# Graph attention over edges sorted by source block, with layer normalisation

A Trainium2 kernel in raw Bass, and a series of changes to it. Each change is traced through the code, then its result is given.

The edges are sorted in six groups, and group g is ranked and sorted while the batches of earlier groups are processed. PE, ACT and DVE each walk the same `PLAN` through `follow`, which places sort pieces between calls of `tiles(m, mm, sorts)` and, after group 0, passes the units into those calls. Pool gathers the key and value rows of each batch (`U = 5` tiles of 128 edges) from `kv_dram` into one of `R = 12` slots of `kv`, with one semaphore of `s_kv` per slot. For each batch DVE multiplies, reduces and clips the scores, ACT takes the exponential, DVE weighs the values, PE sums them through a one-hot matmul, and DVE adds the result into `acc`. Counting semaphores order all of it: `s_sorted` releases a group to Pool, and `s_wv` and `s_res` hold Pool back until earlier batches are used.

## The inputs

The reference program's inputs, by name, type and shape:

~~~text
x: float32 [6250, 96]
src: int32 [106250]
dst: int32 [106250]
L0_gnn_qW: float32 [96, 96]
L0_gnn_kW: float32 [96, 96]
L0_gnn_vW: float32 [96, 96]
~~~

## The kernel

This version passes the check below. Parts that the changes do not touch are left out, as marked.

~~~python
import concourse.bass as bass
from concourse import mybir
from contextlib import ExitStack
def gnn(nc, x, src, dst, qW, kW, vW, out):
    f32, i32, u16 = mybir.dt.float32, mybir.dt.int32, mybir.dt.uint16
    f16, bf16 = mybir.dt.float16, mybir.dt.bfloat16
    ALU = mybir.AluOpType
    ACT = mybir.ActivationFunctionType
    AX = mybir.AxisListType
    P = 128
    N, D = x.shape
    E = src.shape[0]
    HEADS = 4
    DH = D // HEADS
    NB = (N + P - 1) // P
    LASTB = N - (NB - 1) * P
    EP, EC = 125, E // 125
    assert EP * EC == E
    RW = D + HEADS
    U = 5
    R = 12
    SU = 10
    KD = 4
    L = 2
    LS = (4, 6, 8, 8, 8)
    Y = 10
    GC = [140, 110, 130, 160, 160, 150]
    G = len(GC)
    assert sum(GC) == EC and all(c % SU == 0 for c in GC)
    PAD = NB * (P - 1)
    TS, GT, left = [], [], 0
    for g, c in enumerate(GC):
        held = EP * c + left
        TS.append((EP * c + min(left, PAD) + PAD) // P)
        if g < G - 1:
            GT.append((held - PAD) // P // U * U)
            left = held - P * GT[g]
        else:
            alone = -(-(held // P) // U) * U
    PAIRS = -(-NB // 2)
    assert PAIRS % U == 0
    MT = 2 * PAIRS
    GT.append(MT + alone)
    XC = PAD // P + U
    GW = [t + XC for t in GT[:-1]] + GT[-1:]
    NCH = -(-max(TS) // P)
    IW = P * NCH + 1
    assert XC <= min(GT) and max(GW) <= 3 * P and NCH <= 4
    H = SU
    GK = [c // H for c in GC]
    ROUNDS = [[(k, min(k + 10, K)) for k in range(0, K, 10)] for K in GK]
    TV0 = [sum(len(r) for r in ROUNDS[:g]) for g in range(G + 1)]
    KMAX = max(GK)
    C0 = [sum(GC[:g]) for g in range(G + 1)]
    V0 = [c // SU for c in C0]
    B0 = [sum(GT[:g]) // U for g in range(G + 1)]
    T0 = [b * U for b in B0]
    NT, NBT = T0[G], B0[G]
    NG = NBT - PAIRS // U
    MB = B0[G - 1]
    CMAX, TMAX = max(GC), max(TS)
    assert TMAX + 1 <= 512 and P * TMAX < 1 << 16 and IW >= max(GW)
    PC = 7
    NPC = NB // PC
    assert NPC * PC == NB
    PLAN = []
    def gathered(n):
        if n >= MB + MT // U:
            return n - PAIRS // U
        return n if n < MB else MB + (n - MB) // 2
    def last_use(k):
        if k < MB:
            return k
        return MB + 2 * (k - MB) + 1 if k < MB + PAIRS // U else k + PAIRS // U
    def plan_iters(m, count, units=()):
        units = list(units) + [()] * (count - len(units))
        PLAN.append(("iters", m, 0, units))
        return m + count
    def plan_last(m):
        PLAN.append(("iters", m, 0, [()] * (NBT + 2 - m)))
    def shares(count, parts):
        return [count * k // parts for k in range(parts + 1)]
    def plan():
        def rank(g):
            return ([f"mark{i}" for i in range(4)] + [f"tally{r}" for r in range(len(ROUNDS[g]))]
                    + ["pair0", "pair1", "pair2", "pay", "count", "base0", "base1", "bounds"]
                    + [f"sel{i}" for i in range(7)] + ["table", "tree", "own"])
        between = {"mark3": (("lift", 0), ("lift", 1), ("project", 0)),
                   f"tally{len(ROUNDS[0]) - 1}": (("lift", 2),), "count": (("project", 1),),
                   "bounds": (("lift", 3), ("project", 2), ("lift", 4), ("project", 3)),
                   "table": (("lift", 5), ("project", 4), ("lift", 6), ("project", 5), ("project", 6))}
        for name in rank(0):
            PLAN.append(("piece", name, 0))
            for piece, i in between.get(name, ()):
                PLAN.append(("piece", piece, i))
        PLAN.append(("sort", 0, V0[0], V0[1]))
        for name in ("choose", "lower", "differ", "turn", "choice", "pick"):
            PLAN.append(("piece", name, 0))
        m = -L
        for g in range(1, G):
            end = B0[g] - LS[g - 1]
            count = end - m - 2
            names = rank(g) + ["choose"]
            units = V0[g + 1] - V0[g] + 1
            ranked = round(count * (105 * GC[g] + 12000) / (365 * GC[g] + 12000))
            at = shares(len(names), ranked)
            for k in range(ranked):
                m = plan_iters(m, 1)
                for name in names[at[k]:at[k + 1]]:
                    PLAN.append(("piece", name, g))
            at = shares(units, count - ranked)
            PLAN.append(("iters", m, g, [tuple(range(V0[g] + a, V0[g] + b)) for a, b in zip(at, at[1:])]))
            PLAN.append(("piece", "lower", g))
            m = plan_iters(m + count - ranked, 1)
            for name in ("differ", "turn", "choice"):
                PLAN.append(("piece", name, g))
            m = plan_iters(m, 1)
            PLAN.append(("piece", "pick", g))
            assert m == end
        plan_last(m)
    plan()
    kv_dram = nc.dram_tensor("kv_table", [NB * P, 2 * D], f32).ap()
    with ExitStack() as ctx:
        def sb(name, shape, dt):
            return ctx.enter_context(nc.sbuf_tensor(name, shape, dt))
        def pb(name, shape, dt):
            return ctx.enter_context(nc.psum_tensor(name, shape, dt))
        def sem(name):
            return ctx.enter_context(nc.semaphore(name))
        iota_i = sb("iota_i", [P, IW], i32)
        iota_f = sb("iota_f", [P, IW], f32)
        iota_s = sb("iota_s", [P, P, SU], f16)
        pos_h = sb("pos_h", [EP, GC[0]], f16)
        iota_u = sb("iota_u", [P, NB], u16)
        part_i = sb("part_i", [P, 1], i32)
        part_f = sb("part_f", [P, 1], f32)
        ident_f = sb("ident_f", [P, P], f32)
# ... lines 138 to 150 left out
        acc = sb("acc", [P, NB, RW], f32)
        src_i = sb("src_i", [EP, EC], i32)
        dst_i = sb("dst_i", [EP, EC], i32)
        tmp_i = sb("tmp_i", [EP, CMAX], i32)
        bin_u = sb("bin_u", [EP, CMAX], u16)
        held = sb("held", [EP, 3, CMAX], f16)
        pos_t = sb("pos_t", [EP, EC], f32)
        rank_u = sb("rank_u", [EP, CMAX], u16)
        same_u = sb("same_u", [EP, CMAX], u16)
        steps_m = sb("steps_m", [P, max(NB * CMAX, 2 * NPC * PC * D)], f16)
        place_m = sb("place_m", [EP, max(14 * CMAX, 6 * P * SU)], u16)
        kst_m = sb("kst_m", [EP, NB * (KMAX + 2)], f16)
        kb_m = sb("kb_m", [EP, NB * (KMAX + 2)], u16)
        cnt_f = sb("cnt_f", [EP, NB], f32)
        cnt = sb("cnt", [EP, NB], f16)
        step_i = sb("step_i", [EP, NB], i32)
        step_lo = sb("step_lo", [EP, NB], i32)
        need_i = sb("need_i", [P, NB], i32)
# ... lines 169 to 194 left out
        LW = P * SU
        held_b = ps_b_m[0:EP, :].bitcast(f16)[:, 0:3 * CMAX].rearrange("p (i c) -> p i c", i=3)
        def payload(g):
            return [(held_b if g else held)[:, i, 0:GC[g]] for i in range(3)]
# ... lines 199 to 235 left out
        CH = PC * D
# ... lines 237 to 240 left out
        def end_bufs(memory, first):
            return [memory[:, i * CH:(i + 1) * CH].rearrange("p (b d) -> p b d", d=D)
                    for i in range(first, first + NPC)]
        xe = end_bufs(steps_m[:, 0:2 * NPC * CH].bitcast(f32), 0)
        yout = end_bufs(kv_m, 0)
        PARTS = [(0, 1), (1, 3), (3, 5), (5, NPC)]
        HALF = 4
# ... lines 248 to 295 left out
        s_zero = sem("s_zero")
        s_cum = sem("s_cum")
        s_sorted = sem("s_sorted")
        s_acc0 = sem("s_acc0")
        s_kv = [sem(f"s_kv{i}") for i in range(R)]
        s_oneT = sem("s_oneT")
        s_one = sem("s_one")
# ... lines 303 to 321 left out
        s_out = sem("s_out")
        s_past = sem("s_past")
        def wait(eng, s, v):
            if not (isinstance(v, int) and v <= 0):
                eng.wait_ge(s, v)
        def follow(eng, tiles, unit, pieces):
            for what in PLAN:
                if what[0] == "piece":
                    if what[1] in pieces:
                        pieces[what[1]](what[2])
                elif what[0] == "sort":
                    sort_stretch(eng, unit, *what[1:4])
                elif what[0] == "iters":
                    _, m0, g, units = what
                    for k, vs in enumerate(units):
                        late = eng is nc.tensor
                        sorts = [(g, v - late, (v - late) % 2) for v in vs if V0[g] <= v - late < V0[g + 1]]
                        tiles(m0 + k, (m0 + k) % R, sorts if unit else ())
        def sort_stretch(eng, unit, g, v0, v1):
            if not unit:
                return
            a = min(v1, v0 + 2)
            b = a + max(0, v1 - 1 - a) // 2 * 2
            for v in range(v0, a):
                unit(g, v, v % 2)
            if b > a:
                with eng.Fori(a, b - 1, 2) as i:
                    for k in range(2):
                        unit(g, i + k, (a + k) % 2)
            for v in range(b, v1):
                unit(g, v, v % 2)
        def sums_of(g):
            return (ps_a, ps_b) if g == 0 else (ps_a[:, 0:256], ps_a[:, 256:512])
        def there(n):
            return 0 <= n < NBT
        def blocks_of(engine, n):
            return nc.values_load_multi_w_load_instructions(
                blk_s[0:1, bass.ds(n * U, U)], engines=[engine], min_val=0, max_val=NB - 1,
                skip_runtime_bounds_check_because="clamped when the table is made")[1]
        block = ctx.enter_context(nc.Block())
        @block.sync
        def _(sp):
            def load_x(i, to, slot_sem):
                n = PC if i < NPC - 1 else PC - 1
                sp.dma_start(to[:, 0:n, :],
                             x[i * PC * P:(i * PC + n) * P, :].rearrange("(b p) d -> p b d", p=P)).then_inc(slot_sem, 16)
            src_rows = src.rearrange("(p c) -> p c", c=EC)
            sp.dma_start(src_i[:, 0:GC[0]], src_rows[:, 0:GC[0]]).then_inc(s_src[0], 16)
            load_x(0, xc[:, 0], s_x[0])
            for i, w in enumerate((qW, kW, vW)):
                sp.dma_start(w_all[:, i * D:(i + 1) * D], w).then_inc(s_w, 16)
            load_x(1, xc[:, 1], s_x[1])
            sp.dma_start(dst_i[:, :], dst.rearrange("(p c) -> p c", c=EC)).then_inc(s_dst, 16)
# ... lines 375 to 401 left out
        def _(pool):
# ... lines 403 to 411 left out
            def copy_q(i):
                pool.wait_ge(s_prjc, PC * (i + 1))
                nc.gpsimd.tensor_copy(qt[:, i * PC:(i + 1) * PC, :], stg[:, i % 3, :, 0:D]).then_inc(s_qi, 1)
# ... lines 415 to 421 left out
            for g in range(G):
                pool.wait_ge(s_sorted, g + 1)
                for n in range(B0[g], B0[g + 1] if g < G - 1 else NG):
                    nm = n % R
                    if n >= R:
                        pool.wait_ge(s_wv, last_use(n - R) + 1)
                    if Y <= n < MB:
                        pool.wait_ge(s_res, last_use(n - Y) + 1)
                    pool.sem_inc(s_past, 1)
                    for u in range(U):
                        nc.gpsimd.indirect_dma_start(
                            kv[:, nm, u, :], None, kv_dram,
                            bass.IndirectOffsetOnAxis(ap=dst_s[:, n * U + u:n * U + u + 1], axis=0)
                        ).then_inc(s_kv[nm], 16)
            pool.wait_ge(s_bin, V0[G])
            for i in range(NPC):
# ... lines 438 to 443 left out
        def _(pe):
            def transpose_x(i):
                pe.wait_ge(s_x[i % 4], 16 * (i // 4 + 1))
                if i == 0:
                    pe.wait_ge(s_const, 1)
                if i == NPC - 1:
                    pe.wait_ge(s_xl, 16)
                for h, (a, b) in enumerate(((0, 4), (4, PC))):
                    wait(pe, s_xtc, 2 * i + h - 1)
                    for j in range(a, b):
                        xb = xlast[:, :] if i * PC + j == NB - 1 else xc[:, i % 4, j, :]
                        last = nc.tensor.transpose(ps_q[h][0:D, (j - a) * P:(j - a + 1) * P], xb, ident_f[:, :])
                    last.then_inc(s_xt, 1)
            def project(i):
                for j in range(PC):
                    b = i * PC + j
                    if j == 0 or j == 4:
                        pe.wait_ge(s_xtc, 2 * i + 1 + (j == 4))
                    if j == 0 and i == 0:
                        pe.wait_ge(s_w, 48)
                    wait(pe, s_prjc, b - 3)
                    nc.tensor.matmul(ps_p[b % 4][:, 0:3 * D], xT[i % 2][:, j, :], w_all[:, :],
                                     start=True, stop=True).then_inc(s_prj, 1)
            def tally(g, r):
                C, K = GC[g], GK[g]
# ... lines 469 to 479 left out
                last.then_inc(s_tally, 1)
            def count(g):
                pe.wait_ge(s_cnt, g + 1)
                nc.tensor.matmul(ps_a[:, 0:NB], tri_h[0:EP, :], cnt[:, :], start=True, stop=True)
                nc.tensor.matmul(ps_a[:, 64:64 + NB], ones_h[0:EP, :], cnt[:, :],
                                 start=True, stop=True).then_inc(s_pre, 1)
            def table(g):
                w = GW[g] if g < G - 1 else alone
                pe.wait_ge(s_after, g + 1)
                nc.tensor.matmul(ps_a[:, 0:w], weigh_h[0:NB, :], wafter[:, 0:w], start=True, stop=g == 0)
                if g:
                    nc.tensor.matmul(ps_a[:, 0:XC], ones_h[0:1, :], over_b[0:1, :], start=False, stop=True)
                for k in range(NCH):
                    for i in range(2):
                        last = nc.tensor.matmul(ps_a[:, 480 + 2 * k:482 + 2 * k], after[:, k * P + i:(k + 1) * P + i],
                                                coef[:, 2 * i:2 * i + 2], start=i == 0, stop=i == 1)
                last.then_inc(s_tab, 1)
            def turn(g):
                if g:
                    pe.wait_ge(s_choose, g + 1)
                    pe.wait_ge(s_part, g)
                for i, ps in enumerate((ps_a, ps_b)):
                    pe.wait_ge(s_dif, 2 * g + i + 1)
                    if g and i == 0:
                        pe.wait_ge(s_cum, 2 * g + 2)
                    for k in range(NCH):
                        to = ps[:, k * P:(k + 1) * P]
                        last = nc.tensor.matmul(to, dif[:, i, k * P:(k + 1) * P], ident_h[:, :],
                                                start=True, stop=g == 0)
                        if g:
                            last = nc.tensor.matmul(to, goes_on[:, k * P:(k + 1) * P], part[:, i, :],
                                                    start=False, stop=True)
                    last.then_inc(s_turn, 1)
            def pick(g):
                w, parts = GW[g], [(k, min(P, TS[g] - k * P)) for k in range(-(-TS[g] // P))]
                pe.wait_ge(s_choose, g + 1)
                for i, ps in enumerate((ps_a, ps_b)):
                    pe.wait_ge(s_turned, 2 * g + i + 1)
                    for k, n in parts:
                        last = nc.tensor.matmul(ps[:, 0:w], turned[0:n, i, k, :], choice[0:n, k, 0:w],
                                                start=k == 0, stop=g == 0 and k == len(parts) - 1)
                    if g:
                        at = 0 if g < G - 1 else MT
                        last = nc.tensor.matmul(ps[:, at:at + XC], ident_h[:, :], over[:, i, :], start=False, stop=True)
                    if g < G - 1:
# ... lines 525 to 528 left out
            def unit(g, v, vm):
                w = TS[g] + 1
                first = isinstance(v, int) and v == V0[g]
                last = isinstance(v, int) and v == V0[g + 1] - 1
                if first:
                    pe.wait_ge(s_blk, g + 1)
                pe.wait_ge(s_theta, v + 1)
                for to, lhs, s_made in zip(sums_of(g), (lhs_a, lhs_b), (s_lhs_a, s_lhs)):
                    pe.wait_ge(s_made, v + 1)
                    for j in range(SU):
                        steps = theta_d[:, vm, :, j] if g == 0 and j < KD else theta[:, vm, j, 0:w]
                        mm = nc.tensor.matmul(to[:, 0:w], lhs[:, vm, :, j], steps,
                                              start=first and j == 0 and (g == 0 or lhs is lhs_a),
                                              stop=last and j == SU - 1 and (g == 0 or lhs is lhs_b))
                    if last and lhs is lhs_a:
                        mm.then_inc(s_half, 1)
                mm.then_inc(s_bin, 1)
            def tiles(m, mm, sorts):
                n, nm = m + 1, (mm + 1) % R
                if there(n):
                    blks = blocks_of(mybir.EngineType.PE, n)
                    if isinstance(n, int) and n == 0:
                        pe.wait_ge(s_qi, NPC)
                    pe.wait_ge(s_oneT, n + 1)
                    wait(pe, s_prod, n - 1)
                    for u in range(U):
                        last = nc.tensor.matmul(ps_q[nm % 2][:, u * D:(u + 1) * D],
                                                onehT[:, nm % 2, u * P:(u + 1) * P],
                                                qt[:, bass.ds(blks[u], 1), :].rearrange("p a d -> p (a d)"),
                                                start=True, stop=True)
                    last.then_inc(s_q, 1)
                n, nm = m - 1, (mm - 1) % R
                if there(n):
                    pe.wait_ge(s_wv, n + 1)
                    pe.wait_ge(s_onf, n + 1)
                    wait(pe, s_acc, U * (n - 1))
                    for u in range(U):
                        final = isinstance(n, int) and n == NBT - 1
                        to = ps_last[u][:, 0:RW] if final else ps_r[nm % 2][:, u * RW:(u + 1) * RW]
                        last = nc.tensor.matmul(to, oneh[:, nm % 2, u, :], wv[:, nm % 2, u, :],
                                                start=True, stop=True)
                        if final:
                            last.then_inc(s_last, 1)
                    if not final:
                        last.then_inc(s_res, 1)
                n, nm = m + 2, (mm + 2) % R
                if there(n):
                    pe.wait_ge(s_one, n + 1)
                    wait(pe, s_oneT, n - 1)
                    for u in range(U):
                        last = nc.tensor.transpose(ps_t[nm % 2][:, u * P // 2:(u + 1) * P // 2].bitcast(bf16),
                                                   ohb[:, nm % 4, :, u], ident_bf[:, :])
                    last.then_inc(s_ot, 1)
                for sort in sorts:
                    unit(*sort)
# ... lines 584 to 586 left out
        def _(act):
# ... lines 588 to 592 left out
            def copy_xt(i):
                for h, (a, b) in enumerate(((0, 4), (4, PC))):
                    act.wait_ge(s_xt, 2 * i + h + 1)
                    wait(act, s_prj, (i - 2) * PC + b)
                    nc.scalar.activation(xT[i % 2][:, a:b, :].rearrange("p b n -> p (b n)"),
                                         ps_q[h][0:D, 0:(b - a) * P], ACT.Copy).then_inc(s_xtc, 1)
            def project(i):
                if i >= 3:
                    act.wait_ge(s_qi, i - 2)
                    act.wait_ge(s_kvst[i % 3], 16 * (i // 3))
                for j in range(PC):
                    b = i * PC + j
                    act.wait_ge(s_prj, b + 1)
                    nc.scalar.activation(stg[:, i % 3, j, :], ps_p[b % 4][:, 0:3 * D],
                                         ACT.Copy).then_inc(s_prjc, 1)
# ... lines 608 to 620 left out
            def tally(g, r):
                K = GK[g]
                a, b = ROUNDS[g][r]
                if r == 0:
                    wait(act, s_pos, g)
                act.wait_ge(s_tally, TV0[g] + r + 1)
                kst = kst_m[:, 0:NB * (K + 2)].rearrange("p (b k) -> p b k", b=NB)
                nc.scalar.activation(kst[:, :, 2 + a:2 + b],
                                     (ps_a, ps_b)[r % 2][0:EP, 0:NB * (b - a)].rearrange("p (b k) -> p b k", b=NB),
                                     ACT.Copy).then_inc(s_tev, 1)
            def lower(g):
                w = TS[g] + 1
                sums = sums_of(g)
                act.wait_ge(s_half, g + 1)
                wait(act, s_sorted, g)
                if g:
                    act.wait_ge(s_bin, V0[g + 1])
                nc.scalar.activation(cum_a[:, 0:w], sums[0][:, 0:w], ACT.Copy).then_inc(s_cum, 1)
                act.wait_ge(s_bin, V0[g + 1])
                nc.scalar.activation(cum_b[:, 0:w], sums[1][:, 0:w], ACT.Copy).then_inc(s_cum, 1)
            def turn(g):
                wait(act, s_pick, 2 * g)
                for i, ps in enumerate((ps_a, ps_b)):
                    act.wait_ge(s_turn, 2 * g + i + 1)
                    nc.scalar.activation(turned[:, i, :, :], ps[:, 0:P * NCH].rearrange("p (k n) -> p k n", n=P),
                                         ACT.Copy).then_inc(s_turned, 1)
            def tiles(m, mm, sorts):
                if sorts:
                    unit(*sorts[0], halves=(0,))
                n, nm = m, mm
                if there(n):
                    act.wait_ge(s_clip, n + 1)
                    nc.scalar.activation(wv[:, nm % 2, :, D:RW],
                                         clipped[:, nm % 2, :].rearrange("p (u h) -> p u h", h=HEADS),
                                         ACT.Exp).then_inc(s_exp, 1)
                n, nm = m + 2, (mm + 2) % R
                if there(n):
                    wait(act, s_q, n - 1)
                    act.wait_ge(s_ot, n + 1)
                    nc.scalar.activation(onehT[:, nm % 2, :], ps_t[nm % 2][:, 0:U * P // 2].bitcast(bf16),
                                         ACT.Copy).then_inc(s_oneT, 1)
                n, nm = m + 1, (mm + 1) % R
                if there(n):
                    wait(act, s_res, n - 1)
                    act.wait_ge(s_one, n + 1)
                    nc.scalar.activation(oneh[:, nm % 2, :, :], ohb[:, nm % 4, :, :].rearrange("p n u -> p u n"),
                                         ACT.Copy).then_inc(s_onf, 1)
                if sorts:
                    unit(*sorts[0], halves=(1,))
                for sort in sorts[1:]:
                    unit(*sort)
            follow(act, tiles, unit, {"lift": copy_xt, "project": project, "lower": lower, "turn": turn,
                                      **{f"tally{r}": lambda g, r=r: tally(g, r) for r in range(max(len(r) for r in ROUNDS))}})
            act.wait_ge(s_wv, NBT)
            def root(j):
                a, b = PARTS[j][0] * PC, PARTS[j][1] * PC
                act.wait_ge(s_var, j + 1)
                nc.scalar.activation(std[:, a:b], var[:, a:b], ACT.Sqrt).then_inc(s_std, 1)
# ... lines 679 to 690 left out
        def _(dve):
            own = [0]
            def link(ins):
                own[0] += 1
                ins.then_inc(s_own, 1)
                dve.wait_ge(s_own, own[0])
# ... lines 697 to 711 left out
            def group_views(g):
                C, K = GC[g], GK[g]
                return (C, steps_m[0:EP, 0:NB * C].rearrange("p (b c) -> p b c", b=NB),
                        place_m[:, 0:14 * C].rearrange("p (b c) -> p b c", c=C),
                        kst_m[:, 0:NB * (K + 2)].rearrange("p (b k) -> p b k", b=NB),
                        kb_m[:, 0:NB * (K + 2)].rearrange("p (b k) -> p b k", b=NB))
            def mark(g, i):
# ... lines 719 to 730 left out
                if i == 3:
                    last.then_inc(s_mark, 1)
            def pay(g):
                C, c0, c1 = GC[g], C0[g], C0[g + 1]
                s, d, t = src_i[:, c0:c1], dst_i[:, c0:c1], tmp_i[:, 0:C]
# ... lines 736 to 747 left out
            def pair(g, i):
                C, K = GC[g], GK[g]
                if i == 0:
                    link(nc.vector.tensor_scalar(rank_u[:, 0:K], bin_u[:, 0:K], 0.0, None, ALU.mult))
                for d in range(1 + 3 * i, 4 + 3 * i):
                    to = rank_u if d == 1 else same_u
                    link(nc.vector.tensor_tensor(to[:, d * K:C], bin_u[:, d * K:C], bin_u[:, 0:C - d * K],
                                                 ALU.is_equal))
                    if d > 1:
                        link(nc.vector.tensor_tensor(rank_u[:, d * K:C], rank_u[:, d * K:C], same_u[:, d * K:C],
                                                     ALU.add))
            def count(g):
                K = GK[g]
# ... lines 761 to 786 left out
                link(nc.vector.tensor_tensor(kst[:, :, 0], step_i[:, :], step_lo[:, :], ALU.subtract))
            def bounds(g):
                tend, wend, bits = ends[:, 0, :], ends[:, 2, :], ends[:, 3, :]
                link(nc.vector.tensor_scalar(whole_i[:, :], rest_i[:, :], 7, None, ALU.logical_shift_right))
# ... lines 791 to 816 left out
            def table(g):
# ... lines 818 to 821 left out
                else:
                    nc.vector.tensor_copy(blk_s[0:1, T0[g] + MT:NT], ps_a[0:1, 0:alone])
                    nc.vector.tensor_scalar(in_turns(blk_s[0:1, T0[g]:T0[g] + MT]), by_half(iota_f[0:1, 0:MT]),
                                            float(NB - 1), None, ALU.min)
                if g < G - 1:
# ... lines 827 to 833 left out
                if g == 0:
                    nc.vector.tensor_scalar(extra[:, :], wlast, float(-GT[g]), None, ALU.add)
                elif g < G - 1:
                    nc.vector.scalar_tensor_tensor(extra[:, :], wlast, float(-GT[g]), extra[:, :], ALU.add, ALU.add)
                nc.vector.tensor_scalar(whose[:, :], to[:, :, 1], float(-P * 8), None, ALU.add).then_inc(s_blk, 1)
                dve.wait_ge(s_blk, g + 1)
            def in_turns(a):
                return a.rearrange("p (q h r) -> p q h r", h=2, r=U)
            def by_half(a):
                return a.rearrange("p (q r h) -> p q h r", h=2, r=U)
            def choose(g):
                for k in range(-(-TS[g] // P)):
                    w, at = (GW[g], 0) if g < G - 1 else (alone, MT)
                    nc.vector.tensor_scalar(choice[:, k, at:at + w], iota_f[:, 0:w], where[:, k:k + 1], None,
                                            ALU.is_equal)
                    if g == G - 1:
                        nc.vector.tensor_scalar(in_turns(choice[:, k, 0:MT]), by_half(iota_f[:, 0:MT]),
                                                whose[:, k:k + 1], None, ALU.is_equal)
                    else:
# ... lines 853 to 857 left out
            def base(g, i):
                K = GK[g]
                n = 4 if K > 20 else 2
                for q in range(n * i // 2, n * (i + 1) // 2):
                    b0, b1 = NB * q // n, NB * (q + 1) // n
                    a, b = b0 * (K + 2), b1 * (K + 2)
                    link(nc.vector.tensor_tensor_scan(kb_m[:, a:b], kst_m[:, a:b], kst_m[:, a:b],
                                                      0.0 if b0 == 0 else endp[0:EP, b0 - 1:b0], ALU.add, ALU.max))
            def select(g, i):
                C, steps, pl, _, kb = group_views(g)
                K, n = GK[g], NB // 7
                bs = slice(n * i, n * (i + 1))
                to = pl[:, 0:n, :] if i == 0 else pl[:, n:2 * n, :]
                link(nc.vector.tensor_tensor(to.rearrange("p b (j k) -> p b j k", k=K),
                                             steps[:, bs, :].rearrange("p b (j k) -> p b j k", k=K),
                                             kb[:, bs, 1:K + 1].unsqueeze(2).to_broadcast([EP, n, H, K]), ALU.mult))
                if i:
                    link(nc.vector.tensor_tensor(pl[:, 0:n, :], pl[:, 0:n, :], pl[:, n:2 * n, :], ALU.add))
            def tree(g):
                C, _, pl, _, _ = group_views(g)
                for n, h in ((7, 3), (4, 2), (2, 1)):
                    link(nc.vector.tensor_tensor(pl[:, 0:h, :], pl[:, 0:h, :], pl[:, n - h:n, :], ALU.add))
            def own_position(g):
                C, _, pl, _, _ = group_views(g)
                c0, c1 = C0[g], C0[g + 1]
                t, s = tmp_i[:, 0:C], src_i[:, c0:c1]
                link(nc.vector.tensor_tensor(t, pl[:, 0, :], rank_u[:, 0:C], ALU.add))
                link(nc.vector.scalar_tensor_tensor(s, t, P - 1, flip[:, 0:C], ALU.bitwise_and, ALU.bitwise_xor))
                link(nc.vector.tensor_copy(held[:, 2, 0:C], s))
                if g:
                    words = [a.rearrange("p (i c) -> p i c", i=3)[:, :, 0:C // 2]
                             for a in (ps_b_m[0:EP, 0:3 * CMAX // 2].bitcast(i32),
                                       held[:, :, :].rearrange("p i c -> p (i c)").bitcast(i32))]
                    nc.vector.tensor_scalar(words[0], words[1], 0, None, ALU.bitwise_or)
                link(nc.vector.tensor_scalar(t, t, 7, None, ALU.logical_shift_right))
                if g == 0:
                    link(nc.vector.tensor_scalar(pos_h[:, :], t, 0.5, None, ALU.add))
                nc.vector.tensor_scalar(pos_t[:, c0:c1], t, 0.5, None, ALU.add).then_inc(s_pos, 1)
                dve.wait_ge(s_pos, g + 1)
            def unit(g, v, vm, between=lambda i: None):
                if isinstance(v, int) and v == 0:
                    dve.wait_ge(s_wide, 1)
                wait(dve, s_bin, v - 1)
                cols = bass.ds(v * SU, SU)
                here = cols if g == 0 else slice(v * SU - C0[g], v * SU - C0[g] + SU)
                upper, lower, place = payload(g)
                def spread(a):
                    return a[:, here].unsqueeze(1).to_broadcast([EP, P, SU])
                if g == 0:
                    nc.vector.tensor_tensor(theta_d[:, vm, :, :], iota_d[0:EP, :, :],
                                            pos_h[:, cols].unsqueeze(1).to_broadcast([EP, T1, SU])[:, :, 0:KD],
                                            ALU.is_le)
# ... lines 910 to 919 left out
            def differ(g):
                T = TS[g]
                if g == 0:
                    dve.wait_ge(s_zero, 1)
                for i, cum in enumerate((cum_a, cum_b)):
                    dve.wait_ge(s_cum, 2 * g + i + 1)
                    nc.vector.tensor_tensor(dif[:, i, 0:T], cum[:, 0:T], cum[:, 1:T + 1],
                                            ALU.subtract).then_inc(s_dif, 1)
            def pick(g):
# ... lines 929 to 939 left out
                link(nc.vector.tensor_scalar(b, ps_b[:, 0:T], 0.5, None, ALU.mult))
                link(nc.vector.tensor_tensor(a, a, b, ALU.bitwise_or))
                if g == G - 1:
                    am, pm = in_turns(a[:, 0:MT]), in_turns(pad[:, 0:MT])
                    nc.vector.tensor_tensor(pm[:, :, 0, :], pm[:, :, 0, :], pm[:, :, 1, :], ALU.min)
                    link(nc.vector.tensor_tensor(am[:, :, 0, :], am[:, :, 0, :], am[:, :, 1, :], ALU.bitwise_or))
                    nc.vector.tensor_tensor(dst_s[:, t0:t0 + PAIRS].rearrange("p (q r) -> p q r", r=U),
                                            am[:, :, 0, :], pm[:, :, 0, :], ALU.add)
                    a, pad, t0, T = a[:, MT:], pad[:, MT:], t0 + PAIRS, alone
                nc.vector.tensor_tensor(dst_s[:, t0:t0 + T], a, pad, ALU.add).then_inc(s_sorted, 1)
                if g < G - 1:
# ... lines 951 to 959 left out
            def tiles(m, mm, sorts):
                def add_up(u):
                    n, nm = m - 2, (mm - 2) % R
                    if there(n):
                        wait(dve, s_acc, n * U + u)
                        from_ps = ps_r[nm % 2][:, u * RW:(u + 1) * RW]
                        if isinstance(n, int) and n == NBT - 1:
                            dve.wait_ge(s_last, u + 1)
                            from_ps = ps_last[u][:, 0:RW]
                        at = acc[:, bass.ds(blks[u], 1), :].rearrange("p a d -> p (a d)")
                        nc.vector.tensor_tensor(at, at, from_ps, ALU.add).then_inc(s_acc, 1)
                def build():
                    n, nm = m + 2, (mm + 2) % R
                    if there(n):
                        wait(dve, s_ot, n - 3)
                        wait(dve, s_onf, n - 3)
                        nc.vector.tensor_tensor(ohb[:, nm % 4, :, :], iota_t[:, :, :],
                                                loc_s[:, bass.ds(n * U, U)].unsqueeze(1).to_broadcast([P, P, U]),
                                                ALU.is_equal).then_inc(s_one, 1)
                def multiply():
                    n, nm = m, mm
                    if there(n):
                        k, km = gathered(n), gathered(n) % R
                        dve.wait_ge(s_kv[km], 16 * U * (k // R + 1))
                        dve.wait_ge(s_q, n + 1)
                        nc.vector.tensor_tensor(prod[:, nm % 2, :].rearrange("p (u d) -> p u d", u=U),
                                                ps_q[nm % 2][:, 0:U * D].rearrange("p (u d) -> p u d", u=U),
                                                kv[:, km, :, 0:D], ALU.mult).then_inc(s_prod, 1)
                def weigh():
                    n, nm = m - 1, (mm - 1) % R
                    if there(n):
                        km = gathered(n) % R
                        dve.wait_ge(s_exp, n + 1)
                        nc.vector.tensor_tensor(
                            wv[:, nm % 2, :, 0:D].rearrange("p u (h d) -> p u h d", h=HEADS),
                            kv[:, km, :, D:2 * D].rearrange("p u (h d) -> p u h d", h=HEADS),
                            wv[:, nm % 2, :, D:RW].unsqueeze(3).to_broadcast([P, U, HEADS, DH]),
                            ALU.mult).then_inc(s_wv, 1)
                def reduce():
                    n, nm = m, mm
                    if there(n):
                        dve.wait_ge(s_prod, n + 1)
                        nc.vector.tensor_reduce(score[:, nm % 2, :],
                                                prod[:, nm % 2, :].rearrange("p (h d) -> p h d", d=DH),
                                                axis=AX.X, op=ALU.add).then_inc(s_score, 1)
                def clip():
                    n, nm = m, mm
                    if there(n):
                        dve.wait_ge(s_score, n + 1)
                        nc.vector.tensor_scalar(clipped[:, nm % 2, :], score[:, nm % 2, :], -10.0, 10.0,
                                                ALU.max, ALU.min).then_inc(s_clip, 1)
                blks = None
                if isinstance(m, int) and m >= NBT - 1:
                    if m == NBT - 1:
                        coming[m - 1] = blocks_of(mybir.EngineType.DVE, m - 1)
                        coming[m] = blocks_of(mybir.EngineType.DVE, m)
                    blks = coming[m - 2]
                    weigh()
                    if m - 2 < NBT - 1:
                        dve.wait_ge(s_res, m - 2 + 1)
                    for u in range(U):
# ... lines 1021 to 1023 left out
                    clip()
                    return
                if isinstance(m, int) and m == NBT - 2:
                    coming[m - 1] = blocks_of(mybir.EngineType.DVE, m - 1)
                multiply()
# ... lines 1029 to 1042 left out
                else:
                    add_up(3)
                    add_up(4)
            follow(dve, tiles, unit, {"count": count, "table": table, "own": own_position, "pay": pay,
                                      "bounds": bounds, "choose": choose, "differ": differ, "pick": pick,
                                      **{f"mark{i}": lambda g, i=i: mark(g, i) for i in range(4)},
                                      **{f"pair{i}": lambda g, i=i: pair(g, i) for i in range(3)},
# ... lines 1050 to 1070 left out
            def spread_of(j):
                a, b = PARTS[j][0] * PC, PARTS[j][1] * PC
                dve.wait_ge(s_bn, PARTS[j][1])
                nc.vector.tensor_tensor(var[:, a:b], stats[:, a:b, 2], stats[:, a:b, 5], ALU.add)
                nc.vector.tensor_tensor(both[:, a:b], stats[:, a:b, 1], stats[:, a:b, 4], ALU.add)
                link(nc.vector.tensor_tensor(apart[:, a:b], stats[:, a:b, 1], stats[:, a:b, 4], ALU.subtract))
                nc.vector.tensor_scalar(var[:, a:b], var[:, a:b], 1.0 / D, 1e-5, ALU.mult, ALU.add)
                link(nc.vector.scalar_tensor_tensor(apart[:, a:b], apart[:, a:b], 0.25, apart[:, a:b],
                                                    ALU.mult, ALU.mult))
                nc.vector.tensor_tensor(var[:, a:b], var[:, a:b], apart[:, a:b], ALU.add).then_inc(s_var, 1)
            def scale_of(j):
                a, b = PARTS[j][0] * PC, PARTS[j][1] * PC
                dve.wait_ge(s_std, j + 1)
                link(nc.vector.reciprocal(inv[:, a:b], std[:, a:b]))
                nc.vector.scalar_tensor_tensor(shift[:, a:b], both[:, a:b], -0.5, inv[:, a:b],
                                               ALU.mult, ALU.mult).then_inc(s_inv, 1)
# ... lines 1087 to 1105 left out
_INS = ['x', 'src', 'dst', 'L0_gnn_qW', 'L0_gnn_kW', 'L0_gnn_vW']
_OUTS = [((6250, 96), 'float32')]
def kernel(**inputs):
# ... lines 1109 to 1114 left out
    for name in _INS:
        a = _np.ascontiguousarray(inputs[name])
        arrays[f"in_{name}_dram"] = a
        args.append(nc.dram_tensor(f"in_{name}_dram", a.shape, _mybir.dt.from_np(a.dtype), kind="ExternalInput").ap())
    for i, (shape, dtype) in enumerate(_OUTS):
        dt = _mybir.dt.from_np(_np.dtype(dtype))
        args.append(nc.dram_tensor(f"out_{i}_dram", shape, dt, kind="ExternalOutput").ap())
# ... lines 1122 to 1126 left out
~~~

## The check

Each version is built for the chip and then run in the instruction-level simulator with its race detector on. The run must end, and the outputs must be finite and agree with the reference within bounds. A version can fail by a data race (a PSUM bank conflict among them), a semaphore race, a deadlock, NaN or inf, wrong values, a read of memory that it has not written, or a refusal by the build. The simulator fills memory that was never written with NaN and refuses most reads of bytes that still belong to an earlier tile.

## Change 1, to the kernel above

~~~diff
--- before.py
+++ after.py
@@ -18,12 +18,12 @@
     assert EP * EC == E
     RW = D + HEADS
     U = 5
-    R = 12
+    R = 8
     SU = 10
     KD = 4
     L = 2
-    LS = (4, 6, 8, 8, 8)
-    Y = 10
+    LS = (3, 4, 4, 4, 4)
+    Y = 6
     GC = [140, 110, 130, 160, 160, 150]
     G = len(GC)
     assert sum(GC) == EC and all(c % SU == 0 for c in GC)
@@ -65,7 +65,7 @@
     assert NPC * PC == NB
     PLAN = []
     def gathered(n):
-        if n >= MB + MT // U:
+        if not isinstance(n, int) or n >= MB + MT // U:
             return n - PAIRS // U
         return n if n < MB else MB + (n - MB) // 2
     def last_use(k):
@@ -77,7 +77,11 @@
         PLAN.append(("iters", m, 0, units))
         return m + count
     def plan_last(m):
-        PLAN.append(("iters", m, 0, [()] * (NBT + 2 - m)))
+        looped = max(m, MB + MT // U + 1)
+        PLAN.append(("iters", m, 0, [()] * (looped - m)))
+        reps = max(0, NBT - L - looped) // R
+        PLAN.append(("loop", looped, reps))
+        PLAN.append(("iters", looped + reps * R, 0, [()] * (NBT + 2 - looped - reps * R)))
     def shares(count, parts):
         return [count * k // parts for k in range(parts + 1)]
     def plan():
@@ -337,6 +341,11 @@
                         late = eng is nc.tensor
                         sorts = [(g, v - late, (v - late) % 2) for v in vs if V0[g] <= v - late < V0[g + 1]]
                         tiles(m0 + k, (m0 + k) % R, sorts if unit else ())
+                elif what[2]:
+                    _, m0, reps = what
+                    with eng.Fori(0, reps, 1) as i:
+                        for k in range(R):
+                            tiles(i * R + (m0 + k), (m0 + k) % R, ())
         def sort_stretch(eng, unit, g, v0, v1):
             if not unit:
                 return
@@ -353,7 +362,7 @@
         def sums_of(g):
             return (ps_a, ps_b) if g == 0 else (ps_a[:, 0:256], ps_a[:, 256:512])
         def there(n):
-            return 0 <= n < NBT
+            return not isinstance(n, int) or 0 <= n < NBT
         def blocks_of(engine, n):
             return nc.values_load_multi_w_load_instructions(
                 blk_s[0:1, bass.ds(n * U, U)], engines=[engine], min_val=0, max_val=NB - 1,
@@ -979,8 +988,8 @@
                 def multiply():
                     n, nm = m, mm
                     if there(n):
-                        k, km = gathered(n), gathered(n) % R
-                        dve.wait_ge(s_kv[km], 16 * U * (k // R + 1))
+                        k, km = gathered(n), (gathered(n) if isinstance(n, int) else nm - PAIRS // U) % R
+                        dve.wait_ge(s_kv[km], (k - km) * (16 * U // R) + 16 * U)
                         dve.wait_ge(s_q, n + 1)
                         nc.vector.tensor_tensor(prod[:, nm % 2, :].rearrange("p (u d) -> p u d", u=U),
                                                 ps_q[nm % 2][:, 0:U * D].rearrange("p (u d) -> p u d", u=U),
@@ -988,7 +997,7 @@
                 def weigh():
                     n, nm = m - 1, (mm - 1) % R
                     if there(n):
-                        km = gathered(n) % R
+                        km = (gathered(n) if isinstance(n, int) else nm - PAIRS // U) % R
                         dve.wait_ge(s_exp, n + 1)
                         nc.vector.tensor_tensor(
                             wv[:, nm % 2, :, 0:D].rearrange("p u (h d) -> p u h d", h=HEADS),
~~~

The change cuts `R` to 8 with smaller `LS` and `Y`, and runs most of the last batches in a `Fori` loop whose batch number is a run-time expression. Two things are to be checked: whether `multiply` waits on the right `s_kv[km]` for the full count in every repetition, and whether Pool's waits on `s_wv` and `s_res` form no cycle with the pieces placed by `LS`.

`looped` is 137 and `reps` is 37 // 8 = 4, so the loop covers m from 137 to 168. `multiply` sees n from 137 and `weigh` sees n from 136, so `gathered` is n - 5 for both. Each repetition adds 8 to n, hence `(nm - PAIRS // U) % R` is (n - 5) % 8 every time, the slot that Pool filled. `16 * U // R` is 80 // 8 = 10 exactly and k - km is 8 * (k // 8), so the threshold is 80 * (k // 8) + 80. Pool adds 5 * 16 = 80 per batch to a slot, so this is the full count.

`pick(g)` follows `tiles(B0[g] - LS[g - 1] - 1)`. For g = 2 that is `tiles(34)`, after which `s_wv` and `s_res` reach 34. Pool's batch 38, the last before group 2, needs `s_wv` 31 and `s_res` 33. Those counts come from `tiles(31)` and `tiles(33)`, whose gathers are 33 and lower. Pool therefore reaches its `s_sorted` wait with every earlier batch issued. In general the last batch before group g needs `tiles(B0[g] - 6)`, and `LS` is at most 4, so the other groups are alike. In the last group gather n waits for the last use of gather n - 8, whose `weigh` runs in a step that multiplies gather n - 7, so no cycle closes.

Verdict: it passes the check.

Result: the version passed the check.

## Change 2, on top of change 1

This one passes the check and is taken as given; a later change starts from it.

~~~diff
--- before.py
+++ after.py
@@ -18,12 +18,12 @@
     assert EP * EC == E
     RW = D + HEADS
     U = 5
-    R = 8
+    R = 12
     SU = 10
     KD = 4
     L = 2
-    LS = (3, 4, 4, 4, 4)
-    Y = 6
+    LS = (4, 6, 8, 8, 8)
+    Y = 10
     GC = [140, 110, 130, 160, 160, 150]
     G = len(GC)
     assert sum(GC) == EC and all(c % SU == 0 for c in GC)
@@ -988,8 +988,8 @@
                 def multiply():
                     n, nm = m, mm
                     if there(n):
-                        k, km = gathered(n), (gathered(n) if isinstance(n, int) else nm - PAIRS // U) % R
-                        dve.wait_ge(s_kv[km], (k - km) * (16 * U // R) + 16 * U)
+                        k, km = gathered(n), gathered(n) % R
+                        dve.wait_ge(s_kv[km], 16 * U * (k // R + 1))
                         dve.wait_ge(s_q, n + 1)
                         nc.vector.tensor_tensor(prod[:, nm % 2, :].rearrange("p (u d) -> p u d", u=U),
                                                 ps_q[nm % 2][:, 0:U * D].rearrange("p (u d) -> p u d", u=U),
~~~

## Change 3, on top of change 2

~~~diff
--- before.py
+++ after.py
@@ -988,8 +988,8 @@
                 def multiply():
                     n, nm = m, mm
                     if there(n):
-                        k, km = gathered(n), gathered(n) % R
-                        dve.wait_ge(s_kv[km], 16 * U * (k // R + 1))
+                        k, km = gathered(n), (gathered(n) if isinstance(n, int) else nm - PAIRS // U) % R
+                        dve.wait_ge(s_kv[km], (k - km) * (16 * U // R) + 16 * U)
                         dve.wait_ge(s_q, n + 1)
                         nc.vector.tensor_tensor(prod[:, nm % 2, :].rearrange("p (u d) -> p u d", u=U),
                                                 ps_q[nm % 2][:, 0:U * D].rearrange("p (u d) -> p u d", u=U),
~~~

The change rewrites `multiply` so that `km` inside the loop comes from `nm - PAIRS // U` and the `s_kv` threshold comes from `k - km` multiplied by `16 * U // R`. Two things are to be checked: whether `km` names the slot of `kv` that Pool filled for batch `n`, and whether the threshold equals the full count of all `U` gathers into that slot at this `R`.

Inside the loop `follow` calls `tiles(i * R + (m0 + k), (m0 + k) % R, ())`, so `nm` is n modulo 12 in every repetition. The loop starts at 137, past `MB + MT // U` = 136, so the gather number is n - 5 and `(nm - PAIRS // U) % R` is its remainder. Integer batches still use `gathered(n) % R`. Pool fills `kv[:, nm, u, :]` with `nm = n % R`, so `km` names the right slot on both paths.

Each batch makes five gathers of 16, so after gather k the slot's semaphore stands at 80 * (k // 12 + 1). The new factor `16 * U // R` is 80 // 12 = 6, which gives 72 per lap. At k = 12 the wait on `s_kv[0]` is 12 * 6 + 80 = 152, against 160.

The Trainium skill's page "DMA: Bandwidth & Descriptors" says that each of 16 engines posts its own +1 and that only the full count means the data has landed. The wait can pass with eight increments outstanding, and `multiply` may then read `kv[:, km, :, 0:D]` while rows are still in flight.

Verdict: it fails with a semaphore race.

Result: the version failed with a semaphore race.

~~~text
SemaphoreRace: DVE (I-19018) waits for semaphore $157 s_kv0 >= 152, which can be met part-way through Pool (I-345) (incremented it to 96), Pool (I-348) (incremented it to 112), Pool (I-351) (incremented it to 128), Pool (I-354) (incremented it to 144), Pool (I-357) (incremented it to 160): on hardware the wait may pass before all of it has landed.
~~~

## Change 4, to the kernel above

~~~diff
--- before.py
+++ after.py
@@ -979,8 +979,8 @@
                 def multiply():
                     n, nm = m, mm
                     if there(n):
-                        k, km = gathered(n), gathered(n) % R
-                        dve.wait_ge(s_kv[km], 16 * U * (k // R + 1))
+                        k, km = gathered(n), (gathered(n) if isinstance(n, int) else nm - PAIRS // U) % R
+                        dve.wait_ge(s_kv[km], (k - km) * (16 * U // R) + 16 * U)
                         dve.wait_ge(s_q, n + 1)
                         nc.vector.tensor_tensor(prod[:, nm % 2, :].rearrange("p (u d) -> p u d", u=U),
                                                 ps_q[nm % 2][:, 0:U * D].rearrange("p (u d) -> p u d", u=U),
@@ -988,7 +988,7 @@
                 def weigh():
                     n, nm = m - 1, (mm - 1) % R
                     if there(n):
-                        km = gathered(n) % R
+                        km = (gathered(n) if isinstance(n, int) else nm - PAIRS // U) % R
                         dve.wait_ge(s_exp, n + 1)
                         nc.vector.tensor_tensor(
                             wv[:, nm % 2, :, 0:D].rearrange("p u (h d) -> p u h d", h=HEADS),
~~~

The change gives `multiply` and `weigh` a slot formula that also accepts a non-integer batch number, and computes the `s_kv` threshold from `k - km` instead of `k // R`. Two things are to be checked: whether `(k - km) * (16 * U // R) + 16 * U` equals the count after the gathers of batch `k`, and whether `multiply` and `weigh` choose the same `km` for each batch.

Pool issues `U` = 5 gathers per batch, each ending in `.then_inc(s_kv[nm], 16)`, so a slot gains 80 per lap and holds 80 * (k // 12 + 1) after batch k. With R = 12, `16 * U // R` is 80 // 12, and the integer division yields 6. For k below 12, k - km is 0 and the threshold 80 is right. For k = 12, km is 0 and the threshold is 12 * 6 + 80 = 152, while the fifth gather of that batch ends at 160.

By the Trainium skill's page "DMA: Bandwidth & Descriptors", 16 engines each add 1 as their own share lands, so a partial count says nothing about which bytes are present. The wait on `s_kv[0]` can pass in the middle of batch 12. The gap grows by 8 per lap, and at k = 120 the threshold 800 is already the previous lap's full count.

`"iters"` entries pass Python integers, so `multiply` and `weigh` both evaluate `gathered(n) % R` and agree on `km`. They agree on a slot whose rows may not all have arrived.

Verdict: it fails with a semaphore race.

Result: the version failed with a semaphore race.

~~~text
SemaphoreRace: DVE (I-20562) waits for semaphore $157 s_kv0 >= 152, which can be met part-way through Pool (I-345) (incremented it to 96), Pool (I-348) (incremented it to 112), Pool (I-351) (incremented it to 128), Pool (I-354) (incremented it to 144), Pool (I-357) (incremented it to 160): on hardware the wait may pass before all of it has landed.
~~~
